# A change to a kernel

A Trainium2 kernel in raw Bass. Each change is traced through the code before it is run; then its result is given, and at the end why.

## The inputs

The reference program's inputs, by name, type and shape:

~~~text
x: float32 [3125, 32]
src: int32 [100000]
dst: int32 [100000]
edge_attr_4: float32 [100000, 4]
L0_gnn_W1: float32 [64, 64]
L0_gnn_b1: float32 [64]
L0_gnn_W2: float32 [64, 128]
L0_gnn_b2: float32 [128]
L0_gnn_W3: float32 [128, 64]
L0_gnn_b3: float32 [64]
L0_gnn_W4: float32 [64, 32]
L0_gnn_b4: float32 [32]
L2_gnn_weight: float32 [32, 32]
L2_gnn_bias: float32 [32]
L3_gnn_Wl1: float32 [32, 256]
L3_gnn_Wr1: float32 [32, 256]
L3_gnn_att1: float32 [8, 32]
L3_gnn_b1: float32 [32]
L3_gnn_g1: float32 [32]
L3_gnn_be1: float32 [32]
L3_gnn_Wl2: float32 [32, 256]
L3_gnn_Wr2: float32 [32, 256]
L3_gnn_att2: float32 [8, 32]
L3_gnn_b2: float32 [32]
L3_gnn_g2: float32 [32]
L3_gnn_be2: float32 [32]
L3_gnn_Wl3: float32 [32, 256]
L3_gnn_Wr3: float32 [32, 256]
L3_gnn_att3: float32 [8, 32]
L3_gnn_b3: float32 [32]
L3_gnn_g3: float32 [32]
L3_gnn_be3: float32 [32]
~~~

## The kernel

This version passes the check below. Parts that the changes do not touch are left out, as marked.

~~~python
from contextlib import ExitStack
import numpy as np
import concourse.bass as bass
from concourse import mybir
ALU = mybir.AluOpType
ACT = mybir.ActivationFunctionType
AX = mybir.AxisListType
F32 = mybir.dt.float32
BF16 = mybir.dt.bfloat16
I32 = mybir.dt.int32
P = 128
N = 3125
C = 32
E = 100000
W = -(-N // P)
LAST = N - (W - 1) * P
BLOCK = 256
BLOCKS = -(-E // BLOCK)
STEPS = -(-(BLOCKS + W - 1) // 8) * 8
SLOTS = 2 * STEPS
G = SLOTS // 8
HALF = G // 2
ROWS = 4
NO_NODE = 8191
HID = 64
H = 8
HC = H * C
LAYERS = 3
JB = 16
SG = SLOTS // JB
BIG = 1e30
EPS = 1e-5
TAB = C + 3 * C // 2
ZC = HC + H
DVE_SLOTS = 3
NT = -(-(W * P) // 512)
YT = -(-2 * W // 4)
assert G % 4 == 0 and SLOTS % JB == 0 and SG % 4 == 0
def build(nc, x, edge_blocks, L0, W_gcn, b_gcn, gat, out):
    with ExitStack() as ctx:
        def sb(name, shape, dt=F32):
            return ctx.enter_context(nc.sbuf_tensor(name, shape, dt))
        def sem(name):
            return ctx.enter_context(nc.semaphore(name))
        ps = ctx.enter_context(nc.psum_tensor("ps", [P, 8, 512], F32))
        table = nc.dram_tensor("table", [W * P, TAB], F32).ap()
        turned_dram = nc.dram_tensor("turned_dram", [G, P, 8 * P], BF16).ap()
        xs_dram = nc.dram_tensor("xs_dram", [G, P, 8 * C], F32).ap()
        X = sb("X", [P, W, C])
        T1 = sb("T1", [P, W, C])
        T2 = sb("T2", [P, W, C])
        nodecol = sb("nodecol", [P, 12, W])
        acc = sb("acc", [P, W, 272])
        src = sb("src", [P, SLOTS + 16])
        dloc = sb("dloc", [P, SLOTS])
        gone = sb("gone", [P, SLOTS])
        last = sb("last", [P, SLOTS], BF16)
        logit = sb("logit", [P, SLOTS, H])
        order1 = sb("order1", [P, SG, P])
        order2 = sb("order2", [P, SG, P])
# ... lines 61 to 67 left out
        hot = sb("hot", [P, 2, 8, P])
        turned = sb("turned", [P, 2, 8 * P], BF16)
        xwin = sb("xwin", [P, 2, 4, 3 * C], BF16)
        xT = sb("xT", [P, 2, 512])
        ident = sb("ident", [P, P])
        identb = sb("identb", [P, P], BF16)
        iota = sb("iota", [P, P])
# ... lines 75 to 100 left out
        block_no = sb("block_no", [P, 4], I32)
        win = sb("win", [P, 16, W + 1])
        win_i = sb("win_i", [P, 2, W + 1], I32)
        anyreset = sb("anyreset", [P, 2])
        resetrow = sb("resetrow", [1, 2, P])
        powers = [nodecol[:, 2, :], nodecol[:, 4, :], nodecol[:, 2, :], nodecol[:, 7, :], nodecol[:, 2, :]] \
            + [bn[:, 1, :]] * LAYERS + [nodecol[:, 2, :]]
        hotf = hot[:, :, :, :].rearrange("p b j n -> p (b j n)")
        selfcol = hotf[:, 0:4 * W * H].rearrange("p (k w h) -> p k w h", k=4, w=W)
        rest = hotf[:, 4 * W * H:4 * W * H + W * C].rearrange("p (w c) -> p w c", w=W)
        tabf = hotf[:, 0:W * TAB]
        tab = tabf.rearrange("p (w c) -> p w c", w=W)
        xsring = rows[:, :, :, :].rearrange("p b j c -> p (b j c)")[:, 0:4 * 8 * C].rearrange(
            "p (q j c) -> p q j c", q=4, j=8)
        tabparts = tabf.bitcast(BF16).rearrange("p (w c) -> p w c", w=W)
        accf = acc[:, :, :].rearrange("p w c -> p (w c)")
        dst_i = accf[:, 0:1024].bitcast(I32)
        dst_all = accf[:, 1024:2048]
        junk = accf[:, 2048:3072]
        step_no = accf[:, 3072:3072 + STEPS + 4]
        step_win = accf[:, 3500:3500 + STEPS + 4]
        step_blk = accf[:, 3930:3930 + STEPS + 4]
        step_tmp = accf[:, 4360:4360 + STEPS + 4]
        spreads = [t.rearrange("p (g j h) -> p g j h", g=SG, j=JB)
                   for t in (logit[:, :, :].rearrange("p s h -> p (s h)"), accf[:, 0:SLOTS * H])]
# ... lines 126 to 148 left out
        px = [o1[:, k * 2176:(k + 1) * 2176].rearrange("p (j c) -> p j c", j=8) for k in range(2)]
# ... lines 150 to 163 left out
        blocks_in = sem("blocks_in")
        blocks_floated = sem("blocks_floated")
        slots_turned = sem("slots_turned")
        slots_copied = sem("slots_copied")
        flags_spread = sem("flags_spread")
        flags_turned = sem("flags_turned")
        flags_copied = sem("flags_copied")
        table_ready = sem("table_ready")
        table_stored = sem("table_stored")
        begun = sem("begun")
        idx_ready = sem("idx_ready")
        gathered = [sem(f"gathered{b}") for b in range(2)]
        hot_made, hotb_made, halves_made = sem("hot_made"), sem("hotb_made"), sem("halves_made")
        px_made_pool = sem("px_made_pool")
        hot_turned = sem("hot_turned")
        turned_made = sem("turned_made")
        turned_stored = [sem(f"turned_stored{b}") for b in range(2)]
        turned_in = [sem(f"turned_in{b}") for b in range(2)]
        xwin_in = [sem(f"xwin_in{b}") for b in range(2)]
        xd_summed = sem("xd_summed")
        xs_copied = sem("xs_copied")
        lin_copied, prod_made, prod_summed = sem("lin_copied"), sem("prod_made"), sem("prod_summed")
        x_turned = sem("x_turned")
        xT_copied = sem("xT_copied")
        h1_summed, h1_made = sem("h1_summed"), sem("h1_made")
        h2_summed, h2_made = sem("h2_summed"), sem("h2_made")
        h3_summed, h3_made = sem("h3_summed"), sem("h3_made")
        agg_summed = sem("agg_summed")
        acc_added = sem("acc_added")
        srchot_made, degree_summed = sem("srchot_made"), sem("degree_summed")
        z_summed, logit_made = sem("z_summed"), sem("logit_made")
        xs_stored = [sem(f"xs_stored{b}") for b in range(2)]
        xs_in = [sem(f"xs_in{q}") for q in range(4)]
        px_made, p_made = sem("px_made"), sem("p_made")
        root_asked, root_done = sem("root_asked"), sem("root_done")
        order_staged = sem("order_staged")
        order_turned, order_copied = sem("order_turned"), sem("order_copied")
# ... lines 201 to 207 left out
        h3_biased, linked = sem("h3_biased"), sem("linked")
        out_stored = sem("out_stored")
        block = ctx.enter_context(nc.Block())
        def pipelined(eng, both, front, back):
            front(0, 0)
            with eng.Fori(0, HALF - 1) as i:
                both((i, 1), (i, 0))
                both((i + 1, 0), (i, 1))
            both((HALF - 1, 1), (HALF - 1, 0))
            back(HALF - 1, 1)
        def pipelined_by_three(eng, steps):
            end = HALF - 1
            steps((0, 0), None, None, None)
            steps((0, 1), (0, 0), None, None)
            steps((1, 0), (0, 1), (0, 0), None)
            with eng.Fori(0, HALF - 2) as i:
                steps((i + 1, 1), (i + 1, 0), (i, 1), (i, 0))
                steps((i + 2, 0), (i + 1, 1), (i + 1, 0), (i, 1))
            steps((end, 1), (end, 0), (end - 1, 1), (end - 1, 0))
            steps(None, (end, 1), (end, 0), (end - 1, 1))
            steps(None, None, (end, 1), (end, 0))
            steps(None, None, None, (end, 1))
        n_gat = {3 + l: l for l in range(LAYERS)}
        def pool_gathers(pool, pas):
            def group(i, b):
                done = pas * G + 2 * i + b
                pool.wait_ge(table_stored, 16 * (pas + 1))
                pool.wait_ge(idx_ready, done + 1)
                if pas == 0:
                    pool.wait_ge(x_turned, 2 * i + b + 1)
                elif pas < 3:
                    pool.wait_ge(agg_summed, done - 1)
                else:
                    pool.wait_ge(x_turned, (pas - 2) * G + 2 * i + b + 1)
                    pool.wait_ge(xs_copied, (pas - 3) * G + 2 * i + b + 1)
                pool.sem_inc(begun, 1)
                for j in range(8):
                    pool.indirect_dma_start(
                        rows[:, b, j, :], None, table,
                        bass.IndirectOffsetOnAxis(ap=idx[:, b, j:j + 1], axis=0)).then_inc(gathered[b], 16)
            with pool.Fori(0, HALF) as i:
                group(i, 0)
                group(i, 1)
        def weigh(eng, i, q, lo, hi):
            return eng.tensor_tensor(
                px[q % 2][:, lo:hi, 0:HC].rearrange("p j (h c) -> p j h c", h=H),
                logit[:, bass.ds(32 * i + 8 * q + lo, hi - lo), :].unsqueeze(3).broadcast_to([P, hi - lo, H, C]),
                xsring[:, q, lo:hi, :].unsqueeze(2).broadcast_to([P, hi - lo, H, C]), ALU.mult)
        def pool_weighs(pool, l):
            pool.wait_ge(weighed, l + 1)
            def group(i, q):
                pool.wait_ge(agg_summed, (3 + l) * G + 4 * i + q - 1)
                pool.wait_ge(xs_in[q], 16 * (l * (G // 4) + i + 1))
                weigh(pool, i, q, DVE_SLOTS, 8)
                sl = bass.ds(32 * i + 8 * q, 8)
                pool.tensor_tensor(px[q % 2][:, :, HC + H:HC + 2 * H], endmax[:, sl, :],
                                   last[:, sl].unsqueeze(2).broadcast_to([P, 8, H]), ALU.mult
                                   ).then_inc(px_made_pool, 1)
            with pool.Fori(0, G // 4) as i:
                for q in range(4):
                    group(i, q)
        @block.gpsimd
        def _(pool):
            pool.iota(iota[:, :], [[1, P]], 0, 0, allow_small_or_imprecise_dtypes=True).then_inc(consts_made, 1)
            pool.memset(ones[:, :], 1.0).then_inc(consts_made, 1)
            pool.wait_ge(consts_made, 2)
            pool.affine_select(ident[:, :], ones[:, :], [[-1, P]], ALU.is_equal, 0.0, 0, 1).then_inc(consts_made, 1)
            pool.iota(step_no[:, 0:STEPS], [[1, STEPS]], 0, 0, allow_small_or_imprecise_dtypes=True).then_inc(consts_made, 1)
            pool.iota(step_no[:, STEPS:STEPS + 4], [[P, 4]], 0, 1, allow_small_or_imprecise_dtypes=True
                      ).then_inc(consts_made, 1)
            pool.iota(lastmask[:, :], [[0, 1]], 0, 1, allow_small_or_imprecise_dtypes=True).then_inc(consts_made, 1)
            pool.wait_ge(steps_made, 1)
            for g in range(4):
                pool.indirect_dma_start(
                    blocks_i[:, g, :], None, edge_blocks,
                    bass.IndirectOffsetOnAxis(ap=block_no[:, g:g + 1], axis=0)).then_inc(blocks_in, 16)
            pool_gathers(pool, 0)
            pool_gathers(pool, 1)
# ... lines 286 to 290 left out
        def window_of(eng, code, k):
            return nc.s_assert_within(eng.snap((code >> (5 * k)) & 31), 0, W - 1,
                                      skip_runtime_bounds_check_because="DVE clamps the windows that it packs")
        def load_windows(sp, which, i, b):
            done = which * G + 2 * i + b
            sp.wait_ge(xd_summed, done + 1)
            code = sp.value_load(packed[0:1, bass.ds(2 * i + b, 1)], min_val=0, max_val=(1 << 20) - 1)
            for k in range(4):
                w = window_of(sp, code, k)
                sp.dma_start(xwin[:, b, k, :], table[bass.ds(w * P, P), C:TAB].bitcast(BF16)
                             ).then_inc(xwin_in[b], 16)
        def sp_pass0(sp):
            sp.wait_ge(table_stored, 16)
            def front(i, b):
                load_windows(sp, 0, i, b)
            def back(i, b):
                sp.wait_ge(turned_made, 2 * i + b + 1)
                sp.dma_start(turned_dram[bass.ds(2 * i + b, 1), :, :].rearrange("a p c -> (a p) c"),
                             turned[:, b, :]).then_inc(turned_stored[b], 16)
            pipelined(sp, lambda f, k: (front(*f), back(*k)), front, back)
            for b in range(2):
                sp.wait_ge(turned_stored[b], 16 * (HALF + 1))
        def sp_gather_side(sp, l):
            sp.wait_ge(table_stored, 16 * (l + 4))
            def front(i, b):
                load_windows(sp, l + 1, i, b)
                sp.dma_start(turned[:, b, :], turned_dram[bass.ds(2 * i + b, 1), :, :].rearrange("a p c -> (a p) c")
                             ).then_inc(turned_in[b], 16)
            def back(i, b):
                sp.wait_ge(xs_copied, l * G + 2 * i + b + 3)
                sp.dma_start(xs_dram[bass.ds(2 * i + b, 1), :, :].rearrange("a p c -> (a p) c"),
                             xs[:, b, :, :].rearrange("p j c -> p (j c)")).then_inc(xs_stored[b], 16)
            pipelined(sp, lambda f, k: (front(*f), back(*k)), front, back)
            for b in range(2):
                sp.wait_ge(xs_stored[b], 16 * ((l + 1) * HALF + 1))
        def sp_sum_side(sp, l):
            sp.wait_ge(x_turned, (l + 2) * G + 2)
            def group(i, q):
                sp.wait_ge(px_made, l * G + 4 * i + q + 1)
                sp.wait_ge(px_made_pool, l * G + 4 * i + q + 1)
                sp.dma_start(xsring[:, q, :, :].rearrange("p j c -> p (j c)"),
                             xs_dram[bass.ds(4 * i + q, 1), :, :].rearrange("a p c -> (a p) c")
                             ).then_inc(xs_in[q], 16)
            with sp.Fori(0, G // 4) as i:
                for q in range(4):
                    group(i, q)
        def store_table(sp, n):
            sp.wait_ge(table_ready, n + 1)
            sp.dma_start(table.rearrange("(w p) c -> p w c", p=P), tab[:, :, :]).then_inc(table_stored, 16)
        @block.sync
        def _(sp):
            full = BLOCKS // P
            sp.dma_start(dst_i[:, 0:full * BLOCK].rearrange("p (g r) -> p g r", g=full),
                         edge_blocks[0:full * P, BLOCK:2 * BLOCK].rearrange("(p g) r -> p g r", g=full)
                         ).then_inc(edges_in, 16)
            sp.wait_ge(x_zeroed, 2)
            sp.dma_start(dst_i[0:BLOCKS - full * P, full * BLOCK:(full + 1) * BLOCK],
                         edge_blocks[full * P:BLOCKS, BLOCK:2 * BLOCK]).then_inc(edges_in, 16)
# ... lines 349 to 380 left out
        def act_pass0(act):
            def front(i, b):
                g = 2 * i + b
                act.wait_ge(hot_turned, g + 1)
                act.wait_ge(turned_stored[b], 16 * (i + 1))
                act.activation(turned[:, b, :], ps[:, 0:2, :].rearrange("p k c -> p (k c)"), ACT.Copy
                               ).then_inc(turned_made, 1)
            def front2(i, b):
                act.wait_ge(x_turned, 2 * i + b + 3)
                act.activation(xT[:, b, :], ps[:, 3, :], ACT.Copy).then_inc(xT_copied, 1)
            def back(i, b):
                g = 2 * i + b
                act.wait_ge(h1_summed, g + 1)
                act.activation(h1, ps[:, 4, :], ACT.Relu, bias=bcol[:, 0:1]).then_inc(h1_made, 1)
            def back2(i, b):
                g = 2 * i + b
                act.wait_ge(h2_summed, g + 1)
                act.activation(h2, ps[:, 5:7, :].rearrange("p k c -> p (k c)"), ACT.Relu, bias=bcol[:, 1:2]
                               ).then_inc(h2_made, 1)
            def steps(ahead, f, k, behind):
                if k:
                    back(*k)
                    back2(*k)
                if f:
                    front2(*f)
                if ahead:
                    front(*ahead)
            pipelined_by_three(act, steps)
        def pair(b, k):
            n = 2 + 2 * ((4 * b + k) % 3)
            return ps[:, n:n + 2, :]
        def act_gather_side(act, l):
            base = (l + 1) * G
            def front(i, b):
                g = 2 * i + b
                act.wait_ge(gathered[b], 128 * ((3 + l) * HALF + i + 1))
                act.wait_ge(xs_stored[b], 16 * (l * HALF + i + 1))
                act.activation(xs[:, b, :, :], rows[:, b, :, 0:C], ACT.Copy).then_inc(xs_copied, 1)
                act.wait_ge(x_turned, base + g + 3)
                act.activation(xT[:, b, :], ps[:, b, :], ACT.Copy).then_inc(xT_copied, 1)
            def back(i, b):
                for k in range(4):
                    act.wait_ge(z_summed, l * 4 * G + 8 * i + 4 * b + k + 1)
                    act.activation(lin[:, b, 2 * k:2 * k + 2, :], pair(b, k)[:, :, HC:ZC], ACT.Copy
                                   ).then_inc(lin_copied, 1)
            def both(f, k):
                back(*k)
                front(*f)
            pipelined(act, both, front, back)
        def act_sum_side(act, l):
            act.wait_ge(maxima_taken, (l + 1) * (SG // 4))
            act.activation(logit[:, :, :], logit[:, :, :], ACT.Exp).then_inc(weighed, 1)
            act.wait_ge(weighed, l + 1)
            def group(i, b):
                act.wait_ge(agg_summed, (3 + l) * G + 2 * i + b - 1)
                sl = bass.ds(16 * i + 8 * b, 8)
                act.activation(px[b][:, :, HC:HC + H], logit[:, sl, :], ACT.Copy).then_inc(p_made, 1)
            with act.Fori(0, HALF) as i:
                group(i, 0)
                group(i, 1)
        def act_small(act, n, rows_):
            act.wait_ge(small_turned, n + 1)
            for k in range(NT):
                c = min(512, W * P - 512 * k)
                act.activation(nodeT[0:rows_, 512 * k:512 * k + c], ps[0:rows_, k, 0:c], ACT.Copy
                               ).then_inc(small_copied, 1)
        def act_root(act, n):
            act.wait_ge(root_asked, n + 1)
            act.activation(root[:, 0:powers[n].shape[1]], powers[n], ACT.Sqrt).then_inc(root_done, 1)
# ... lines 450 to 487 left out
        def pe_dst_rows(pe, b, bank):
            for j in range(8):
                q = 64 * (j % 2) + C
                for s in range(3):
                    mm = pe.matmul(ps[q:q + C, bank, (j // 2) * P:(j // 2 + 1) * P],
                                   xwin[:, b, j // 2, s * C:(s + 1) * C], turned[:, b, j * P:(j + 1) * P],
                                   start=(s == 0), stop=(s == 2))
            mm.then_inc(xd_summed, 1)
        def pe_src_rows(pe, b, bank):
            for j in range(8):
                q = 64 * (j % 2)
                for s in range(3):
                    mm = pe.matmul(ps[q:q + C, bank, (j // 2) * P:(j // 2 + 1) * P],
                                   rowparts[b][:, j, 2 * C + s * C:2 * C + (s + 1) * C], identb[:, :],
                                   start=(s == 0), stop=(s == 2))
            mm.then_inc(x_turned, 1)
        def pe_pass0(pe):
            def front_a(i, b):
                pe.wait_ge(hotb_made, 2 * i + b + 1)
                for j in range(8):
                    mm = pe.matmul(ps[:, j // 4, (j % 4) * P:(j % 4 + 1) * P], hotb[:, b, j, :], identb[:, :],
                                   start=True, stop=True)
                mm.then_inc(hot_turned, 1)
            def front_b(i, b):
                pe.wait_ge(turned_made, 2 * i + b + 1)
                pe.wait_ge(xwin_in[b], 64 * (i + 1))
                pe_dst_rows(pe, b, 3)
            def front_c(i, b):
                pe.wait_ge(gathered[b], 128 * (i + 1))
                pe_src_rows(pe, b, 3)
            def back_a(i, b):
                g = 2 * i + b
                pe.wait_ge(xT_copied, g + 1)
                pe.matmul(ps[:, 4, :], w1[:, :], xT[:, b, :], start=True, stop=True).then_inc(h1_summed, 1)
            def back_b(i, b):
                pe.wait_ge(h1_made, 2 * i + b + 1)
                for q in range(2):
                    mm = pe.matmul(ps[:, 5 + q, :], w2[:, q, :], h1, start=True, stop=True)
                mm.then_inc(h2_summed, 1)
            def back_c(i, b):
                pe.wait_ge(h2_made, 2 * i + b + 1)
                for j in range(8):
                    at = (j % 2) * 512 + (j // 2) * P
                    mm = pe.matmul(ps[:, 7, j * HID:(j + 1) * HID], h2[:, at:at + P], w3[:, :], start=True, stop=True)
                mm.then_inc(h3_summed, 1)
            def back_d(i, b):
                pe.wait_ge(h3_made, 2 * i + b + 1)
                pe.wait_ge(hot_made, 2 * i + b + 1)
                pe.wait_ge(acc_added, 8 * i + 4 * b + 1)
                for j in range(8):
                    k = j // 2
                    mm = pe.matmul(ps[:, 2, k * (HID + 1):(k + 1) * (HID + 1)], hot[:, b, j, :], h3[:, j, :],
                                   start=(j % 2 == 0), stop=(j % 2 == 1))
                mm.then_inc(agg_summed, 1)
            def steps(ahead, f, k, behind):
                for step, group in ((back_a, k), (front_b, f), (back_d, behind), (back_b, k), (front_c, f),
                                    (front_a, ahead), (back_c, k)):
                    if group:
                        step(*group)
            pipelined_by_three(pe, steps)
        def pe_gcn(pe, pas):
            base = pas * G
            def group(i, b):
                g = base + 2 * i + b
                if pas == 1:
                    pe.wait_ge(srchot_made, 4 * i + 2 * b + 2)
                    for j in range(8):
                        pe.matmul(ps[:, 7, 0:W], srchot[:, b, j, 0:P], srchot[:, b, j, P:P + W],
                                  start=False, stop=False, skip_group_check=True)
                pe.wait_ge(hot_made, g + 1)
                pe.wait_ge(gathered[b], 128 * (pas * HALF + i + 1))
                pe.wait_ge(acc_added, 4 * g - 3)
                for j in range(8):
                    k = j // 2
                    mm = pe.matmul(ps[:, b, k * 3 * C:(k + 1) * 3 * C], hotb[:, b, j, :],
                                   rowparts[b][:, j, 2 * C:5 * C],
                                   start=(j % 2 == 0), stop=(j % 2 == 1))
                mm.then_inc(agg_summed, 1)
            if pas == 1:
                pe.wait_ge(zeros_made, 1)
# ... lines 568 to 575 left out
        def pe_gather_side(pe, l):
            base = (l + 1) * G
            def front_a(i, b):
                pe.wait_ge(turned_in[b], 16 * (l * HALF + i + 1))
                pe.wait_ge(xwin_in[b], 64 * ((l + 1) * HALF + i + 1))
                pe_dst_rows(pe, b, b)
            def front_b(i, b):
                pe.wait_ge(gathered[b], 128 * ((3 + l) * HALF + i + 1))
                pe_src_rows(pe, b, b)
            def back(i, b):
                pe.wait_ge(xT_copied, base + 2 * i + b + 1)
                for k in range(4):
                    n = l * 4 * G + 8 * i + 4 * b + k
                    pe.wait_ge(prod_made, n + 1 + (b == 0 and k < 2))
                    for q in range(2):
                        mm = pe.matmul(pair(b, k)[:, q, 0:ZC], xT[:, b, k * P:(k + 1) * P], wcat[l][:, q, :],
                                       start=True, stop=True)
                    mm.then_inc(z_summed, 1)
            def both(f, k):
                front_a(*f)
                back(*k)
                front_b(*f)
            pe.wait_ge(zn_read, (l + 1) * W)
            pipelined(pe, both, lambda i, b: (front_a(i, b), front_b(i, b)), back)
        def pe_order(pe, l):
            for n in range(SG // 4):
# ... lines 602 to 604 left out
                for k in range(4):
                    mm = pe.transpose(ps[:, n % 4, k * P:(k + 1) * P], staged[:, n % 2, k * P:(k + 1) * P], ident[:, :])
                mm.then_inc(order_turned, 1)
            for k in range(2):
                pe.wait_ge(carry_asked, 4 * l + 2 * k + 1 + 2)
                pe.transpose(ps[0:1, 4, 0:P], carrycol[:, 2 * k:2 * k + 1], ident[:, :]).then_inc(carry_turned, 1)
                pe.wait_ge(carry_asked, 4 * l + 2 * k + 2 + 2)
                pe.transpose(ps[:, 5, 0:1], carry[0:1, 2 * k + 1, :], ident[0:1, 0:1]).then_inc(carry_turned, 1)
            pe.wait_ge(back_asked, l + 1)
            for n in range(SG // 4):
                if n >= 4:
                    pe.wait_ge(back_copied, l * (SG // 4) + n - 3)
                for k in range(4):
                    mm = pe.transpose(ps[:, n % 4, k * P:(k + 1) * P], order1[:, 4 * n + k, :], ident[:, :])
                mm.then_inc(back_turned, 1)
        def pe_sum_side(pe, l):
            def group(i, b):
                g = l * G + 2 * i + b
                pe.wait_ge(halves_made, 2 * g + 2)
                pe.wait_ge(p_made, g + 1)
                pe.wait_ge(px_made, g + 5)
                pe.wait_ge(px_made_pool, g + 5)
                pe.wait_ge(acc_added, 12 * G + 4 * g - 3)
                for j in range(8):
                    mm = pe.matmul(ps[:, 4 * b + j // 2, 0:HC + 2 * H], hot[:, b, j, :], px[b][:, j, :],
                                   start=(j % 2 == 0), stop=(j % 2 == 1))
                mm.then_inc(agg_summed, 1)
            with pe.Fori(0, HALF) as i:
                group(i, 0)
                group(i, 1)
        def pe_small(pe, n, src_, cols, weight):
            pe.wait_ge(small_asked, n + 1)
            for w in range(W):
                mm = pe.transpose(ps[0:cols, w // 4, (w % 4) * P:(w % 4 + 1) * P], src_[:, w, 0:cols], ident[:, :])
            mm.then_inc(small_turned, 1)
            pe.wait_ge(small_copied, NT * (n + 1))
            if weight is not None:
                for w in range(W):
                    mm = pe.matmul(out_at(w), nodeT[0:cols, w * P:(w + 1) * P], weight, start=True, stop=True)
                mm.then_inc(small_summed, 1)
        def out_at(w):
            return ps[:, 7, w * C:(w + 1) * C] if w < 16 else ps[:, 0, (w - 16) * C:(w - 15) * C]
        def pe_self_sums(pe, l):
            for w in range(W):
                if w >= 8:
                    pe.wait_ge(zn_read, l * W + w - 7)
                pe.matmul(ps[:, w % 8, 0:ZC], nodeT[0:C, w * P:(w + 1) * P], wsum[l][:, :],
                          start=True, stop=True).then_inc(zn_summed, 1)
# ... lines 653 to 666 left out
                                   start=(t == 0), stop=(t == 1))
            mm.then_inc(y_summed, 1)
            for s in range(2):
                pe.wait_ge(bn_asked, 2 * l + s + 1)
                pe.matmul(ps[:, 1 + s, 0:C], ones[:, :], bn[:, 0, :], start=True, stop=True).then_inc(bn_summed, 1)
        @block.tensor
        def _(pe):
            pe.sem_inc(xd_summed, 2)
            pe.sem_inc(x_turned, 2)
            for b in range(2):
                pe.sem_inc(turned_stored[b], 16)
                pe.sem_inc(xs_stored[b], 16)
            pe.sem_inc(xs_copied, 2)
            pe.sem_inc(prod_made, 3)
            pe.sem_inc(acc_added, 1)
            pe.wait_ge(consts_made, 6)
            pe.wait_ge(counts_made, 1)
            pe.matmul(ps[:, 0, 0:W - 1], ones[:, :], win[:, 0, 1:W], start=True, stop=True).then_inc(counts_summed, 1)
            pe.wait_ge(blocks_floated, 1)
            for g in range(4):
                for rp in range(2):
                    for k in range(4):
                        r, hf = 2 * rp + k // 2, k % 2
                        at = r * BLOCK + hf * P
                        mm = pe.transpose(ps[:, 2 * g + rp, k * P:(k + 1) * P], blocks_f[:, g, at:at + P], ident[:, :])
# ... lines 692 to 711 left out
            for l in range(LAYERS):
# ... lines 713 to 717 left out
                pe_attention_out(pe, l)
        def wide(ap, cols):
            return ap.unsqueeze(2).broadcast_to([ap.shape[0], ap.shape[1], cols])
        def down(ap, k):
            return ap.unsqueeze(1).broadcast_to([ap.shape[0], k, ap.shape[1]])
        @block.vector
        def _(v):
            chain = [0]
            def link(ins):
                chain[0] += 1
                ins.then_inc(linked, 1)
                v.wait_ge(linked, chain[0])
            def tt(o, a, b, op):
                link(v.tensor_tensor(o, a, b, op))
            def ts(o, a, s1, s2, op0, op1=ALU.bypass):
                link(v.tensor_scalar(o, a, s1, s2, op0, op1))
            def stt(o, a, s_, b, op0, op1):
                link(v.scalar_tensor_tensor(o, a, s_, b, op0, op1))
            def cp(o, a):
                link(v.tensor_copy(o, a))
            asked = [0]
            def rsqrt():
                x_ = powers[asked[0]]
                asked[0] += 1
                v.sem_inc(root_asked, 1)
                v.wait_ge(root_done, asked[0])
                r_, t_ = root[:, 0:x_.shape[1]], root[:, C:C + x_.shape[1]]
                link(v.reciprocal(r_, r_))
                tt(t_, x_, r_, ALU.mult)
                tt(t_, t_, r_, ALU.mult)
                ts(t_, t_, -0.5, 1.5, ALU.mult, ALU.add)
                tt(x_, r_, t_, ALU.mult)
            def layernorm(of):
                mean, var = nodecol[:, 1, :], nodecol[:, 2, :]
                link(v.tensor_reduce(mean, of, AX.X, ALU.add))
                ts(mean, mean, 1.0 / C, None, ALU.mult)
                tt(T2[:, :, :], of, wide(mean, C), ALU.subtract)
                tt(rest[:, :, :], T2[:, :, :], T2[:, :, :], ALU.mult)
                link(v.tensor_reduce(var, rest[:, :, :], AX.X, ALU.add))
                ts(var, var, 1.0 / C, EPS, ALU.mult, ALU.add)
                rsqrt()
                tt(X[:, :, :], T2[:, :, :], wide(var, C), ALU.mult)
            def give_table(of):
                hi, mid, lo = (tabparts[:, :, (2 + k) * C:(3 + k) * C] for k in range(3))
                cp(tab[:, :, 0:C], of)
                cp(hi, of)
                tt(T2[:, :, :], of, hi, ALU.subtract)
                cp(mid, T2[:, :, :])
                tt(T2[:, :, :], T2[:, :, :], mid, ALU.subtract)
                cp(lo, T2[:, :, :])
                v.sem_inc(table_ready, 1)
            def out_parts():
                return [(slice(0, 16), ps[:, 7, :].rearrange("p (w c) -> p w c", c=C)),
                        (slice(16, W), ps[:, 0, 0:(W - 16) * C].rearrange("p (w c) -> p w c", c=C))]
            def make_hot(i, b, to, made):
                v.tensor_tensor(to[:, b, :, :], wide(dloc[:, bass.ds(16 * i + 8 * b, 8)], P),
                                down(iota[:, :], 8), ALU.is_equal).then_inc(made, 1)
            def stage(pas, i, b):
                v.wait_ge(gathered[b], 128 * (pas * HALF + i + 1))
                v.tensor_copy(idx[:, b, :], src[:, bass.ds(16 * i + 8 * b + 16, 8)]).then_inc(idx_ready, 1)
            def add_steps(pas, i, b, banks, cols, between=()):
                g = pas * G + 2 * i + b
                code = v.value_load(packed[0:1, bass.ds(2 * i + b, 1)], min_val=0, max_val=(1 << 20) - 1)
                windows = [window_of(v, code, k) for k in range(4)]
                v.wait_ge(agg_summed, g + 1)
                for k, w in enumerate(windows):
                    at = acc[:, bass.ds(w, 1), 0:cols].rearrange("p a c -> p (a c)")
                    v.wait_ge(acc_added, 4 * g + k + 1)
                    v.tensor_tensor(at, at, banks[k], ALU.add).then_inc(acc_added, 1)
                    if k < len(between):
                        between[k]()
# ... lines 789 to 858 left out
            tt(last[:, :], sltmp, valid, ALU.mult)
            def in_order(ap):
                return ap.rearrange("p (j g) -> p g j", j=JB).unsqueeze(3).broadcast_to([P, SG, JB, H])
            cp(spreads[0], in_order(prevf))
# ... lines 863 to 886 left out
            def bias0(i, b):
                g = 2 * i + b
                v.wait_ge(h3_summed, g + 1)
                v.tensor_tensor(h3[:, :, 0:HID], ps[:, 7, :].rearrange("p (j c) -> p j c", j=8),
                                down(b3row[:, :], 8), ALU.add).then_inc(h3_biased, 1)
                v.wait_ge(h3_biased, g + 1)
                v.tensor_scalar(h3[:, :, 0:HID], h3[:, :, 0:HID], 0.0, None, ALU.max).then_inc(h3_made, 1)
            def steps0(ahead, f, k, behind):
                if ahead:
                    if k:
                        v.wait_ge(hot_turned, 2 * ahead[0] + ahead[1] - 1)
                    make_hot(*ahead, hotb, hotb_made)
                if behind:
                    add0(*behind)
                if f:
                    make_hot(*f, hot, hot_made)
                    stage(0, *f)
                if k:
                    bias0(*k)
            def add0(i, b):
                add_steps(0, i, b, [ps[:, 2, k * (HID + 1):(k + 1) * (HID + 1)] for k in range(4)], HID + 1)
            pipelined_by_three(v, steps0)
            v.wait_ge(acc_added, 4 * G + 1)
            v.sem_inc(small_asked, 1)
            count, most, inv, rs, dis, out_rs = (nodecol[:, k, :] for k in (0, 1, 3, 4, 5, 7))
            cp(count, acc[:, :, HID])
            ts(most, count, 1.0, None, ALU.max)
            link(v.reciprocal(inv, most))
            cp(rs, most)
            ts(empty[:, :], count, 0.0, -BIG, ALU.is_equal, ALU.mult)
            v.wait_ge(small_summed, 1)
            tt(T1[:, :, :], wide(count, C), down(b4row[:, :], W), ALU.mult)
            for w, o in out_parts():
                tt(T1[:, w, :], T1[:, w, :], o, ALU.add)
            tt(T1[:, :, :], T1[:, :, :], wide(inv, C), ALU.mult)
            tt(T1[:, :, :], T1[:, :, :], X[:, :, :], ALU.add)
# ... lines 923 to 926 left out
            def gcn(pas):
                def front(i, b):
                    if pas == 1:
                        sl = bass.ds(16 * i + 8 * b, 8)
                        v.tensor_tensor(srchot[:, b, :, 0:P], wide(src_b[:, sl], P), down(iota[:, :], 8), ALU.is_equal
                                        ).then_inc(srchot_made, 1)
                        v.tensor_tensor(srchot[:, b, :, P:P + W], wide(src_a[:, sl], W), down(iota[:, 0:W], 8),
                                        ALU.is_equal).then_inc(srchot_made, 1)
                    make_hot(i, b, hotb, hot_made)
                    stage(pas, i, b)
                def back(i, b):
                    add_steps(pas, i, b, [ps[:, b, k * 3 * C:(k + 1) * 3 * C] for k in range(4)], 3 * C)
# ... lines 939 to 984 left out
            def scans(l):
                begin = newF[:, :, :].rearrange("p a b -> p (a b)")
                end = newR[:, :, :].rearrange("p a b -> p (a b)")
                L = SG * P
                def carries(k, column, resets):
                    cp(carrycol[:, 2 * k:2 * k + 1], column)
                    v.sem_inc(carry_asked, 1)
                    v.wait_ge(carry_turned, 2 + 4 * l + 2 * k + 1)
                    cp(carry[0:1, 2 * k, :], ps[0:1, 4, 0:P])
                    link(v.memset(carry[0:1, 2 * k + 1, :], -BIG))
                    got = carry[0:1, 2 * k, :].rearrange("p (j h) -> p h j", h=H)
                    res = resets.rearrange("p (j h) -> p h j", h=H)
                    to = carry[0:1, 2 * k + 1, :].rearrange("p (j h) -> p h j", h=H)
                    for h in range(H):
                        if k == 0:
                            o, a, c = to[:, h, 1:JB], res[:, h, 0:JB - 1], got[:, h, 0:JB - 1]
                        else:
                            o, a, c = to[:, h, JB - 2::-1], res[:, h, JB - 1:0:-1], got[:, h, JB - 1:0:-1]
                        link(v.tensor_tensor_scan(o, a, c, -BIG, ALU.add, ALU.max))
                    v.sem_inc(carry_asked, 1)
                    v.wait_ge(carry_turned, 2 + 4 * l + 2 * k + 2)
                    cp(carrycol[:, 2 * k + 1:2 * k + 2], ps[:, 5, 0:1])
                    return carrycol[:, 2 * k + 1:2 * k + 2]
                v.wait_ge(order_copied, (l + 1) * (SG // 4))
                link(v.tensor_tensor_scan(o2, begin, o1, -BIG, ALU.add, ALU.max))
                c = carries(0, o2[:, L - 1:L], resetrow[0:1, 0, :])
                link(v.tensor_tensor_scan(o2, begin, o1, c, ALU.add, ALU.max))
                link(v.tensor_tensor_scan(o1[:, ::-1], end[:, ::-1], o2[:, ::-1], -BIG, ALU.add, ALU.max))
                c = carries(1, o1[:, 0:1], resetrow[0:1, 1, :])
                link(v.tensor_tensor_scan(o1[:, ::-1], end[:, ::-1], o2[:, ::-1], c, ALU.add, ALU.max))
                v.sem_inc(back_asked, 1)
                by_stretch = [t.rearrange("p s h -> p (s h)").rearrange("p (j x) -> p j x", j=JB)
                              for t in (logit[:, :, :], endmax)]
                for n in range(SG // 4):
                    v.wait_ge(back_copied, l * (SG // 4) + n + 1)
                    lg, m = (t[:, :, 4 * n * H:4 * (n + 1) * H] for t in by_stretch)
                    v.tensor_tensor(lg, lg, m, ALU.subtract).then_inc(maxima_taken, 1)
            def stage_orders(l):
                view = logit[:, :, :].rearrange("p (j g) h -> p g j h", j=JB)
                v.wait_ge(logit_made, (l + 1) * G)
                for n in range(SG // 4):
                    if n >= 2:
                        v.wait_ge(order_turned, l * (SG // 4) + n - 1)
                    v.tensor_copy(staged[:, n % 2, :].rearrange("p (g j h) -> p g j h", g=4, j=JB),
                                  view[:, 4 * n:4 * n + 4, :, :]).then_inc(order_staged, 1)
            for l in range(LAYERS):
                give_table(X[:, :, :])
                v.sem_inc(small_asked, 1)
                for w in range(W):
# ... lines 1034 to 1036 left out
                    stt(prodself[:, w, :], ps[:, w % 8, 0:HC], 0.0, attrow[l][:, :], ALU.max, ALU.mult)
                    v.tensor_copy(lself[:, w, :], ps[:, w % 8, HC:ZC]).then_inc(zn_read, 1)
                selfsum = selfcol[:, 0, :, :]
                v.wait_ge(table_stored, 16 * (l + 4))
# ... lines 1041 to 1044 left out
                def back(i, b):
                    g = l * G + 2 * i + b
                    for k in range(4):
                        v.wait_ge(lin_copied, 4 * g + k + 1)
                        v.scalar_tensor_tensor(prod[b][:, 2 * k:2 * k + 2, :], pair(b, k)[:, :, 0:HC], 0.0,
                                               down(attrow[l][:, :], 2), ALU.max, ALU.mult).then_inc(prod_made, 1)
                    v.wait_ge(prod_made, 4 * g + 7)
                    sums = zsum[:, b, :]
                    v.tensor_reduce(sums, prod[b].rearrange("p j (h c) -> p (j h) c", h=H), AX.X, ALU.add
                                    ).then_inc(prod_summed, 1)
                    v.wait_ge(prod_summed, 2 * g + 1)
                    v.tensor_tensor(sums, sums, lin[:, b, :, :].rearrange("p j h -> p (j h)"), ALU.add
                                    ).then_inc(prod_summed, 1)
                    v.wait_ge(prod_summed, 2 * g + 2)
                    sl = bass.ds(16 * i + 8 * b, 8)
                    v.tensor_tensor(logit[:, sl, :], sums.rearrange("p (j h) -> p j h", h=H), wide(gone[:, sl], H),
                                    ALU.add).then_inc(logit_made, 1)
                pipelined(v, lambda f, k: (back(*k), stage(3 + l, *f)), lambda i, b: None, back)
                stage_orders(l)
                scans(l)
                def match(i, q, half):
                    v.tensor_tensor(hot[:, q % 2, 4 * half:4 * half + 4, :],
                                    wide(dloc[:, bass.ds(32 * i + 8 * q + 4 * half, 4)], P), down(iota[:, :], 4),
                                    ALU.is_equal).then_inc(halves_made, 1)
                def weigh_rows(i, q):
                    v.wait_ge(xs_in[q], 16 * (l * (G // 4) + i + 1))
                    weigh(v, i, q, 0, DVE_SLOTS).then_inc(px_made, 1)
                def step(add, make):
                    work = () if make is None else (lambda: match(*make, 0), lambda: match(*make, 1),
                                                    lambda: weigh_rows(*make))
                    if add is None:
                        for w in work:
                            w()
                    else:
                        i, q = add
                        add_steps(3 + l, 2 * i + q // 2, q % 2,
                                  [ps[:, 4 * (q % 2) + k, 0:HC + 2 * H] for k in range(4)], HC + 2 * H, work)
                v.wait_ge(weighed, l + 1)
                v.wait_ge(acc_zeroed, l + 1)
                step(None, (0, 0))
                step(None, (0, 1))
                with v.Fori(0, G // 4 - 1) as i:
# ... lines 1087 to 1141 left out
def kernel(**inputs):
# ... lines 1143 to 1148 left out
    def given(name, a):
        a = _np.ascontiguousarray(a)
        arrays[f"in_{name}"] = a
        return nc.dram_tensor(f"in_{name}", a.shape, _mybir.dt.from_np(a.dtype), kind="ExternalInput").ap()
# ... lines 1153 to 1164 left out
    out = nc.dram_tensor("out_0", (N, C), _mybir.dt.from_np(_np.dtype("float32")), kind="ExternalOutput").ap()
# ... lines 1166 to 1169 left out
~~~

## The check

Each version is built for the chip and then run in the instruction-level simulator with its race detector on. The run must end, and the outputs must be finite and agree with the reference within bounds. A version can fail by a data race, a semaphore race, a deadlock, NaN or inf, wrong values, a read of memory that it has not written, or a refusal by the build. The simulator fills memory that was never written with NaN and refuses most reads of bytes that still belong to an earlier tile.

## Change 1, to the kernel above

~~~diff
--- before.py
+++ after.py
@@ -45,6 +45,7 @@
         ps = ctx.enter_context(nc.psum_tensor("ps", [P, 8, 512], F32))
         table = nc.dram_tensor("table", [W * P, TAB], F32).ap()
         turned_dram = nc.dram_tensor("turned_dram", [G, P, 8 * P], BF16).ap()
+        hot_dram = nc.dram_tensor("hot_dram", [G, P, 8 * P], F32).ap()
         xs_dram = nc.dram_tensor("xs_dram", [G, P, 8 * C], F32).ap()
         X = sb("X", [P, W, C])
         T1 = sb("T1", [P, W, C])
@@ -110,6 +111,9 @@
         rest = hotf[:, 4 * W * H:4 * W * H + W * C].rearrange("p (w c) -> p w c", w=W)
         tabf = hotf[:, 0:W * TAB]
         tab = tabf.rearrange("p (w c) -> p w c", w=W)
+        hotring = [hot[:, 0, :, :], hot[:, 1, :, :],
+                   turned[:, :, :].rearrange("p a b -> p (a b)").bitcast(F32).rearrange("p (j n) -> p j n", j=8),
+                   xT[:, :, :].rearrange("p a b -> p (a b)").rearrange("p (j n) -> p j n", j=8)]
         xsring = rows[:, :, :, :].rearrange("p b j c -> p (b j c)")[:, 0:4 * 8 * C].rearrange(
             "p (q j c) -> p q j c", q=4, j=8)
         tabparts = tabf.bitcast(BF16).rearrange("p (w c) -> p w c", w=W)
@@ -173,7 +177,9 @@
         begun = sem("begun")
         idx_ready = sem("idx_ready")
         gathered = [sem(f"gathered{b}") for b in range(2)]
-        hot_made, hotb_made, halves_made = sem("hot_made"), sem("hotb_made"), sem("halves_made")
+        hot_made, hotb_made = sem("hot_made"), sem("hotb_made")
+        hot_stored = [sem(f"hot_stored{b}") for b in range(2)]
+        hot_in = [sem(f"hot_in{q}") for q in range(4)]
         px_made_pool = sem("px_made_pool")
         hot_turned = sem("hot_turned")
         turned_made = sem("turned_made")
@@ -307,9 +313,13 @@
                 sp.wait_ge(turned_made, 2 * i + b + 1)
                 sp.dma_start(turned_dram[bass.ds(2 * i + b, 1), :, :].rearrange("a p c -> (a p) c"),
                              turned[:, b, :]).then_inc(turned_stored[b], 16)
+                sp.wait_ge(hot_made, 2 * i + b + 1)
+                sp.dma_start(hot_dram[bass.ds(2 * i + b, 1), :, :].rearrange("a p c -> (a p) c"),
+                             hot[:, b, :, :].rearrange("p j n -> p (j n)")).then_inc(hot_stored[b], 16)
             pipelined(sp, lambda f, k: (front(*f), back(*k)), front, back)
             for b in range(2):
                 sp.wait_ge(turned_stored[b], 16 * (HALF + 1))
+                sp.wait_ge(hot_stored[b], 16 * (HALF + 1))
         def sp_gather_side(sp, l):
             sp.wait_ge(table_stored, 16 * (l + 4))
             def front(i, b):
@@ -325,12 +335,18 @@
                 sp.wait_ge(xs_stored[b], 16 * ((l + 1) * HALF + 1))
         def sp_sum_side(sp, l):
             sp.wait_ge(x_turned, (l + 2) * G + 2)
+            sp.wait_ge(order_turned, (l + 1) * (SG // 4))
+            sp.wait_ge(z_summed, (l + 1) * 4 * G)
             def group(i, q):
                 sp.wait_ge(px_made, l * G + 4 * i + q + 1)
                 sp.wait_ge(px_made_pool, l * G + 4 * i + q + 1)
+                sp.wait_ge(agg_summed, (3 + l) * G + 4 * i + q - 3)
                 sp.dma_start(xsring[:, q, :, :].rearrange("p j c -> p (j c)"),
                              xs_dram[bass.ds(4 * i + q, 1), :, :].rearrange("a p c -> (a p) c")
                              ).then_inc(xs_in[q], 16)
+                sp.dma_start(hotring[q].rearrange("p j n -> p (j n)"),
+                             hot_dram[bass.ds(4 * i + q, 1), :, :].rearrange("a p c -> (a p) c")
+                             ).then_inc(hot_in[q], 16)
             with sp.Fori(0, G // 4) as i:
                 for q in range(4):
                     group(i, q)
@@ -618,20 +634,20 @@
                     mm = pe.transpose(ps[:, n % 4, k * P:(k + 1) * P], order1[:, 4 * n + k, :], ident[:, :])
                 mm.then_inc(back_turned, 1)
         def pe_sum_side(pe, l):
-            def group(i, b):
-                g = l * G + 2 * i + b
-                pe.wait_ge(halves_made, 2 * g + 2)
+            def group(i, q):
+                g = l * G + 4 * i + q
+                pe.wait_ge(hot_in[q], 16 * (l * (G // 4) + i + 1))
                 pe.wait_ge(p_made, g + 1)
                 pe.wait_ge(px_made, g + 5)
                 pe.wait_ge(px_made_pool, g + 5)
                 pe.wait_ge(acc_added, 12 * G + 4 * g - 3)
                 for j in range(8):
-                    mm = pe.matmul(ps[:, 4 * b + j // 2, 0:HC + 2 * H], hot[:, b, j, :], px[b][:, j, :],
+                    mm = pe.matmul(ps[:, 4 * (q % 2) + j // 2, 0:HC + 2 * H], hotring[q][:, j, :], px[q % 2][:, j, :],
                                    start=(j % 2 == 0), stop=(j % 2 == 1))
                 mm.then_inc(agg_summed, 1)
-            with pe.Fori(0, HALF) as i:
-                group(i, 0)
-                group(i, 1)
+            with pe.Fori(0, G // 4) as i:
+                for q in range(4):
+                    group(i, q)
         def pe_small(pe, n, src_, cols, weight):
             pe.wait_ge(small_asked, n + 1)
             for w in range(W):
@@ -676,6 +692,7 @@
             for b in range(2):
                 pe.sem_inc(turned_stored[b], 16)
                 pe.sem_inc(xs_stored[b], 16)
+                pe.sem_inc(hot_stored[b], 16)
             pe.sem_inc(xs_copied, 2)
             pe.sem_inc(prod_made, 3)
             pe.sem_inc(acc_added, 1)
@@ -899,6 +916,7 @@
                 if behind:
                     add0(*behind)
                 if f:
+                    v.wait_ge(hot_stored[f[1]], 16 * (f[0] + 1))
                     make_hot(*f, hot, hot_made)
                     stage(0, *f)
                 if k:
@@ -1062,16 +1080,11 @@
                 pipelined(v, lambda f, k: (back(*k), stage(3 + l, *f)), lambda i, b: None, back)
                 stage_orders(l)
                 scans(l)
-                def match(i, q, half):
-                    v.tensor_tensor(hot[:, q % 2, 4 * half:4 * half + 4, :],
-                                    wide(dloc[:, bass.ds(32 * i + 8 * q + 4 * half, 4)], P), down(iota[:, :], 4),
-                                    ALU.is_equal).then_inc(halves_made, 1)
                 def weigh_rows(i, q):
                     v.wait_ge(xs_in[q], 16 * (l * (G // 4) + i + 1))
                     weigh(v, i, q, 0, DVE_SLOTS).then_inc(px_made, 1)
                 def step(add, make):
-                    work = () if make is None else (lambda: match(*make, 0), lambda: match(*make, 1),
-                                                    lambda: weigh_rows(*make))
+                    work = () if make is None else (lambda: weigh_rows(*make),)
                     if add is None:
                         for w in work:
                             w()
~~~

### Trace

1. The diff in order.
 - `hot_dram` [104, 128, 1024] F32 is added in DRAM.
 - `hotring` names four F32 [P, 8, 128] buffers: both slots of `hot`, then all of `turned` bitcast, then all of `xT`.
 - `halves_made` goes. `hot_stored[2]` and `hot_in[4]` arrive.
 - `sp_pass0` `back` also stores `hot[:, b]`; its end waits `hot_stored`.
 - `sp_sum_side` gains waits on `order_turned`, `z_summed`, `agg_summed`, and a load into `hotring[q]`.
 - `pe_sum_side` runs by q over `hotring`, waiting on `hot_in[q]`.
 - PE presets each `hot_stored[b]` by 16.
 - `steps0` waits `hot_stored` before `make_hot(*f, hot, hot_made)`.
 - `match` leaves the sum side; `work` is now one item.

2. Constants: BLOCKS = 391, W = 25, STEPS = 416, SLOTS = 832, G = 104, HALF = 52, G // 4 = 26, SG = 52, TAB = 80. Shapes: `turned` holds 2·1024 bf16 = 1024 F32 per partition, and `xT` holds 2·512 = 1024 F32; both match 8·128. No SBUF is added. The loads are plain HWDGE copies with F32 on both sides, so no cast is needed.

3. Does the ring overwrite a slot of `hot` during its store in pass 0? Group (i, b) waits `hot_stored[b] >= 16*(i+1)`. The preset is 16, so (0, b) passes. (1, b) needs 32, the store of (0, b). (51, 1) needs 832: preset plus 51 stores, through i = 50. That covers every overwrite inside the loop. Each store waits `hot_made`, which follows that wait, so one DMA per semaphore is in flight and 16 partial increments cannot mix. The preset also comes before the first store, through the DVE's wait.

4. Can the new SP wait on `hot_made` close a cycle? SP runs front(g+1), then back(g). DVE's step f = g first does add0(g-2), which needs PE `back_d(g-2)`. PE issues that in its step f = g, after `front_b(g)`, which needs SP front(g). SP front(g) sits after back(g-2), which needs `hot_made` g-1, given by DVE's step f = g-2. That is two steps earlier, so the chain descends. `turned` is stored before the wait on `hot_made`, so ACT is held only by back(g-2)'s wait. No cycle.

5. Sum side, slot reuse: group 4i+q waits `agg_summed >= (3+l)*G + 4i + q - 3`. The count after group n of this layer is (3+l)·G + n + 1, so this is completion of group n = 4i+q-4, the slot's last reader. At i = 0 the value is at most the previous total, (3+l)·G. At i = 25, q = 3 it asks for group 99. DVE at add(g) makes g+2, whose `xs_in` needs aggregate g-2, which is earlier. No deadlock from that.

6. Sum side, first writes. `hotring[2]` overlays `turned`, read by `pe_dst_rows` in the gather side. `hotring[3]` overlays `xT`, read by the z matmuls. SP waits `z_summed >= (l+1)*4*G`, after the last of those on the PE, whose matmuls complete in program order. `hot` holds `selfcol`, used by DVE. `order_turned >= (l+1)*13` follows `order_staged`, issued after DVE's gather loop and self work, each DVE group there waited on. Part of the `selfcol` code and part of `pe_order` are left out, so uses of `selfcol` later than `stage_orders` cannot be excluded, though `scans` prints none.

7. `hot_in[q]`: one load per q per trip. PE waits 16·(l·26 + i + 1), the exact full count. The next load on the same q waits for the aggregate that followed that wait, so increments do not overlap. The data are 0/1 rows made from the same `dloc` group, 16i+8b in pass 0 against `bass.ds(4*i+q)` in the DRAM index: group 4i+q = 2i'+b. Values agree. DRAM order: SP itself waits both `hot_stored[b] >= 16*53` before later loads on its queue, which is full completion.

8. PE's new loop: bank group 4·(q % 2) and `px[q % 2]` equal the former b, because group 4i+q has parity q % 2. The removed `halves_made` wait protected only the DVE's match. `p_made`, `px_made`, `px_made_pool` and `acc_added` remain. `between` with one entry is handled by `if k < len(between)`.

9. After pass 0: who writes `hot` next, and does that writer know that the last stores have read it? The last two stores are groups 102 and 103, (51, 0) and (51, 1). Their completions take `hot_stored[b]` to 16·53 = 848. The largest DVE wait in `steps0` is 16·52 = 832. The only wait for 848 is `sp.wait_ge(hot_stored[b], 16 * (HALF + 1))`, on SP.

10. What does the DVE do next? After `pipelined_by_three(v, steps0)` it waits `acc_added` (its own), increments `small_asked`, waits `small_summed` (from the PE, through `small_copied` from ACT), and goes on to T1 and then the next table. `give_table` writes `cp(tab[:, :, 0:C], of)`, and `tab` is `hotf[:, 0:W * TAB]` = elements 0 to 1999 of 2048, both slots of `hot`. `layernorm` writes `rest`, elements 800 to 1599, also both slots. A new table must be given before pass 1: `pool_gathers(pool, 1)` waits `table_stored >= 32`, and `store_table` waits `table_ready >= n + 1`.

11. Could SP's own wait pass on to the DVE? SP learns of the store's end after its loop and then needs `table_ready` from the DVE to store the next table. That runs DVE to SP, after the DVE has written `tab`. The store of the table itself is behind the wait; the DVE's write is not. `small_summed` depends on PE and ACT; their printed last-group waits are `turned_made`, `xT_copied`, `h1_made` and the like, none of which counts `hot_stored`. Lines 923 to 926 and 349 to 380 are left out. Since the diff leaves them unaltered, they cannot name `hot_stored`; a transitive order through another SP signal is not shown.

12. Does `agg_summed` order it instead? It orders the PE's read of `hot` by group 103, which was enough before. A DMA store is another reader: SP issues it at `hot_made >= 104`, but its reading of SBUF finishes later, and the Trainium skill's DMA page says only the full semaphore count tells that a DMA is done. A 512 KiB store takes microseconds. Even where the DVE arrives later, nothing orders the two.

13. The same question after the sum side: there `hot` is filled by loads whose full counts the PE waited on before its matmuls, and the DVE waits `agg_summed` in `add_steps`. That place closes.

14. Weighing: the ring arithmetic, the deadlock question and the DRAM order close on printed lines, and so does the sum side but for the later uses of `selfcol` left open in step 6. What stays open beyond that is the tail of pass 0: SP's DMA reads of both slots of `hot` for groups 102 and 103, against the DVE's writes into `rest` and `tab`. No printed wait on the DVE reaches 848, so the detector should report unordered accesses to SBUF there, ahead of any later failure. A hidden ordering is the main route to a pass. The forecast is a data race.

Verdict before the run: it fails with a data race (chance of passing: 12 in 100).

### Result

The version failed with a data race.

~~~text
RaceCondition: Single-core race (core 0)
WRITE(hot) without proper synchronization with prior op READ(hot) that updates hot_stored0 to 848, but this WRITE only waited on hot_stored0 >= 832. The prior op is SDMA packets on HWDGE queue of SP (qSPDynamicHW) engines 0,1,2,3,4,5,6,7,8,9,10,11,12,13,14,15 (#626 on engine 0).
Prior Instruction I-1213 :  SP DMACopy wait:S[hot_made]>=103 out=[dt.float32@hot_dram_set+13369344:[[1024, 128], [1, 1024]]] in=[dt.float32@hot_set:[[2048, 128], [1, 1024]]] queue=qSPDynamicHW mode=Copy oob_is_err=True cce_op=AluOpType.bypass single_packet=False ant_dge_precooked=True  update:S[hot_stored0]+=16
Current Instruction I-7502 : DVE TensorTensor wait:S[linked]>=203 out=[dt.float32@hot_set+800:[[2048, 128], [1, 800]]] in=[dt.float32@T2_set:[[800, 128], [1, 800]], dt.float32@T2_set:[[800, 128], [1, 800]]] op=AluOpType.mult  update:S[linked]++1
~~~

## Trying a fix

Steps 9 to 11 already found this: the DVE's multiply writes `hot` from element 800, which is `rest` in `layernorm`, having waited for `hot_stored0` 832, while the last store of slot 0 brings 848. The DVE needs both full counts, 16 * (HALF + 1), straight after `steps0`, before either alias.

~~~diff
--- before.py
+++ after.py
@@ -925,4 +925,6 @@
                 add_steps(0, i, b, [ps[:, 2, k * (HID + 1):(k + 1) * (HID + 1)] for k in range(4)], HID + 1)
             pipelined_by_three(v, steps0)
+            for b in range(2):
+                v.wait_ge(hot_stored[b], 16 * (HALF + 1))
             v.wait_ge(acc_added, 4 * G + 1)
             v.sem_inc(small_asked, 1)
~~~

Each semaphore reaches 848 from its preset of 16 and 52 stores, so both last reads end before `rest` or `tab` is written. The stores need `hot_made`, already given, and nothing the DVE does later, so no cycle arises. No space is added. The risk is a second fault in the sum side that this race hid, likely around `selfcol` or the SP's new waits, since some of those lines are left out. Chance of passing: 82 in 100.

The patched version passed the check.

The run confirms that full counts on both slots, awaited by the DVE after `steps0`, remove the race; no fault showed in the sum side. The patched version was not run on a chip. The patch cures the fault and keeps the whole change. It gives up overlap between the last two stores and the DVE's work before its first write to `hot`. That the multiply is `layernorm`'s fits its printed line, but the call is left out.

## Why change 1 failed

To a compute engine, a DMA's full count shows that the DMA has finished reading its source; its issue or the count of an earlier store does not, and here nothing else ordered the DVE's later write after that read; the rule comes from the message and the Trainium skill's DMA page. Before the change, `agg_summed`, awaited in `add_steps`, ordered the only printed reader in pass 0, the PE.

A chip has no order here either. A late store would put wrong one-hot rows in `hot_dram`; the many instructions between likely hide it (not run).

The trace in hindsight. Step 4 is wrong in one detail: the DVE's step f = g first waits on `hot_turned` and makes `hotb` for group g+1, and only then does add0(g-2). Its conclusion stands, since that wait asks for the PE's `front_a(g-1)`, issued two steps earlier. Steps 9 to 12 decided it and hold. The result settles step 11's doubt: no signal through the left-out lines 349 to 380 or 923 to 926 orders the pair. Step 6 left later uses of `selfcol` open because of left-out lines; the run of the patched version reported no fault there.

To carry over. When a DMA store is added as a new reader of a buffer reused in a loop, check that every write by a compute engine after the loop, under any alias of that buffer, is ordered after the full count of the last store from each slot it touches, since a wait placed before each overwrite inside the loop does not cover those last stores.
